# A change to a kernel

A Trainium2 kernel in raw Bass. Each change is traced through the code before it is run; then its result is given, and at the end why.

## The inputs

From the reference program:

~~~python
kernel_name = 'mk_perceiver_d4_seqx_r8_e424c1'
~~~

The reference program's inputs, by name, type and shape:

~~~text
x: float32 [2, 128, 256]
ctx_2048: float32 [2, 2048, 256]
mask_BxS2_ik0: int32 [2, 2048]
mask_Bx1xSxS_fk0: float32 [2, 1, 128, 128]
mask_BxS2_ff1: float32 [2, 2048]
L0_xattn_Wq: float32 [256, 256]
L0_xattn_Wg: float32 [256, 256]
L0_xattn_bg: float32 [256]
L0_xattn_Wkv: float32 [512, 256]
L0_xattn_Wo: float32 [256, 256]
L0_attn_Wq: float32 [256, 256]
L0_attn_bq: float32 [256]
L0_attn_Wk: float32 [256, 256]
L0_attn_bk: float32 [256]
L0_attn_Wv: float32 [256, 256]
L0_attn_bv: float32 [256]
L0_attn_Wo: float32 [256, 256]
L0_attn_bo: float32 [256]
L0_ffn_W1: float32 [1024, 256]
L0_ffn_W2: float32 [256, 1024]
L0_ffn_W3: float32 [1024, 256]
L1_xattn_Wq: float32 [256, 256]
L1_xattn_bq: float32 [256]
L1_xattn_Wk: float32 [256, 256]
L1_xattn_bk: float32 [256]
L1_xattn_Wv: float32 [256, 256]
L1_xattn_bv: float32 [256]
L1_xattn_Wo: float32 [256, 256]
L1_xattn_bo: float32 [256]
L1_xattn_ln_gamma: float32 [256]
L1_xattn_ln_beta: float32 [256]
L1_xattn_residual_scale: float32 []
L1_attn_w_qkv: float32 [256, 6144]
L1_attn_w_o: float32 [2048, 256]
L1_ffn_weight: float32 [256, 256]
L1_ffn_norm_weight: float32 [256]
L2_xattn_Wq: float32 [256, 256]
L2_xattn_Wk: float32 [256, 256]
L2_xattn_Wv: float32 [256, 256]
L2_xattn_Wo: float32 [256, 256]
L2_xattn_gate: float32 [1, 32, 1, 1]
L2_attn_wq_a: float32 [256, 64]
L2_attn_q_a_norm_w: float32 [64]
L2_attn_wq_b: float32 [64, 2048]
L2_attn_wkv_a: float32 [256, 128]
L2_attn_kv_a_norm_w: float32 [64]
L2_attn_wkv_b: float32 [64, 2048]
L2_attn_wo: float32 [1024, 256]
L2_ffn_W_up: float32 [1024, 256]
L2_ffn_b_up: float32 [1024]
L2_ffn_W_down: float32 [128, 1024]
L2_ffn_b_down: float32 [128]
L2_ffn_W_q: float32 [1024, 128]
L2_ffn_keys: float32 [8, 45, 2, 64]
L2_ffn_down_embed: float32 [2048, 128]
L2_ffn_up_embed: float32 [2048, 256]
L3_xattn_Wq: float32 [256, 256]
L3_xattn_bq: float32 [256]
L3_xattn_Wk: float32 [256, 256]
L3_xattn_bk: float32 [256]
L3_xattn_Wv: float32 [256, 256]
L3_xattn_bv: float32 [256]
L3_xattn_Wqf: float32 [64, 16]
L3_xattn_Wkf: float32 [64, 16]
L3_xattn_Wo: float32 [256, 256]
L3_xattn_bo: float32 [256]
L3_attn_Wq: float32 [256, 256]
L3_attn_Wk: float32 [256, 256]
L3_attn_Wv: float32 [256, 256]
L3_attn_Wo: float32 [256, 256]
L3_ffn_gate_w: float32 [256, 64]
L3_ffn_bias: float32 [64]
L3_ffn_w_gate: float32 [64, 256, 96]
L3_ffn_w_up: float32 [64, 256, 96]
L3_ffn_w_down: float32 [64, 96, 256]
L3_ffn_ws_gate: float32 [256, 96]
L3_ffn_ws_up: float32 [256, 96]
L3_ffn_ws_down: float32 [96, 256]
~~~

## The kernel

This version passes the check below. Parts that the changes do not touch are left out, as marked.

~~~python
from contextlib import ExitStack
import numpy as np
import concourse.bass as bass
from concourse import mybir
ALU = mybir.AluOpType
ACT = mybir.ActivationFunctionType
AX = mybir.AxisListType.X
F32 = mybir.dt.float32
BF16 = mybir.dt.bfloat16
I32 = mybir.dt.int32
U32 = mybir.dt.uint32
P = 128
B = 2
D = 256
KC = D // P
T = B * P
S2 = 2048
NT = S2 // P
# ... lines 19 to 25 left out
def rope_small():
    inv = 1.0 / 10000.0 ** (np.arange(0, 8, 2, dtype=np.float32) / 8)
# ... lines 28 to 32 left out
def rope_yarn():
# ... lines 34 to 45 left out
    inv = inter * (1.0 - keep) + extra * keep
# ... lines 47 to 51 left out
def constants():
    i = np.arange(P)
    eye = np.eye(P, dtype=np.float32)
    cos8, sin8 = rope_small()
    cy, sy = rope_yarn()
    return {
        "ident": eye,
        "minus_half": np.full((P, 2 * B), -0.5, np.float32),
        "ones": np.ones((P, P), np.float32),
        "first_row": np.broadcast_to(i[:, None] == 0, (P, P)).astype(np.float32),
        "block16": (i[:, None] // 16 == i[None, :] // 16).astype(np.float32),
        "head16": (i[:, None] // 16 == np.arange(8)[None, :]).astype(np.float32),
        "head8": (i[:, None] // 8 == np.arange(16)[None, :]).astype(np.float32),
        "pair64": (i[:, None] // 64 == np.arange(34)[None, :] // 17).astype(np.float32),
        "causal": np.where(i[:, None] >= i[None, :], 0.0, NEG_LARGE).astype(np.float32),
        "before": (i[:, None] < i[None, :]).astype(np.float32),
        "of_trio": (i[:, None] % 32 // 8 == np.arange(1, 4)[None, :]).astype(np.float32),
        "first_of_32": (i[:, None] % 32 == 0).astype(np.float32),
        "hadamard": hadamard(P),
        "decay": np.exp(-np.arange(P, dtype=np.float32) / P)[:, None].astype(np.float32),
# ... lines 72 to 77 stand in the diff
    k, n = w.shape[0] // P, w.shape[1]
    return w.reshape(k, P, n).transpose(1, 0, 2).reshape(P, k * n)
def every_row(v):
    v = np.asarray(v).reshape(1, -1)
    return np.broadcast_to(v, (P, v.shape[1]))
def per_channel(v):
# ... lines 84 to 92 left out
class Fields:
    def __init__(self, widths):
        self.at, n = {}, 0
        for name, w in widths:
            self.at[name] = (n, w)
            n += w
        self.n = n
# ... lines 100 to 102 left out
class Layer:
    def __init__(self, env, name):
        self.env, self.nc, self.name = env, env.nc, name
        self.stack, self.sems = ExitStack(), []
        self.n = env.layers_begun
        env.layers_begun += 1
    def sb(self, name, shape, dt=F32):
        return self.stack.enter_context(self.nc.sbuf_tensor(f"{self.name}_{name}", shape, dt))
    def bank(self, name):
        return self.stack.enter_context(self.nc.psum_tensor(f"{self.name}_bank_{name}", [P, 512], F32))
    def banks(self, name, n):
        return self.stack.enter_context(self.nc.psum_tensor(f"{self.name}_banks_{name}", [P, n * 512], F32))
    def sem(self, name):
        s = self.nc.alloc_semaphore(f"{self.name}_{name}")
        self.sems.append(s)
        return s
    def begin(self, eng):
        if self.n:
            eng.wait_ge(self.env.s_layer, self.n)
        if self.n >= 2:
            eng.wait_ge(self.env.s_cleared, self.n - 1)
        eng.sem_inc(self.env.s_begun, 1)
# ... lines 125 to 131 left out
        self.env.previous_sems = self.sems
class Chain:
    def __init__(self, eng, sem):
        self.eng, self.sem, self.n = eng, sem, 0
    def __call__(self, ins):
        self.n += 1
        ins.then_inc(self.sem, 1)
        self.eng.wait_ge(self.sem, self.n)
class InvSqrt:
    def __init__(self, L, name, n=B):
        self.L, self.n = L, n
        self.sum, self.out = L.sb(f"{name}_plus_eps", [P, n]), L.sb(f"{name}_inv_sqrt", [P, n])
        self.s_sum, self.s_out = L.sem(f"{name}_plus_eps_ready"), L.sem(f"{name}_inv_sqrt_ready")
    def vector(self, dve, value, eps):
        self.L.nc.vector.tensor_scalar(self.sum[:, :], value, eps, None, ALU.add).then_inc(self.s_sum, 1)
        dve.wait_ge(self.s_out, 1)
# ... lines 148 to 151 left out
class Head:
    def __init__(self, L, bank):
        self.L, self.bank = L, bank
        self.xn = L.sb("xn", [P, B, D])
        self.xT = L.sb("xT", [P, KC, T])
        self.stats = L.sb("ln_stats", [P, B, 6])
        self.mv = L.sb("ln_mv", [P, B, 2])
        self.rstd = InvSqrt(L, "ln_var")
        self.s_norm = L.sem("normed")
        self.s_turn = L.sem("xn_turned")
        self.s_xT = L.sem("xT_ready")
    def vector(self, dve, chain):
        nc, x = self.L.nc, self.L.env.x
        for b in range(B):
            i = nc.vector.bn_stats(self.stats[:, b, :], x[:, b, :])
        chain(i)
        for b in range(B):
            i = nc.vector.bn_aggr(self.mv[:, b, :], self.stats[:, b, :])
        chain(i)
        self.rstd.vector(dve, self.mv[:, :, 1], LN_EPS)
        for b in range(B):
            nc.vector.tensor_scalar(self.xn[:, b, :], x[:, b, :], self.mv[:, b, 0:1], self.rstd.out[:, b:b + 1],
                                    ALU.subtract, ALU.mult).then_inc(self.s_norm, 1)
    def gpsimd(self, pool):
        self.rstd.gpsimd(pool)
    def tensor(self, pe, idle=0):
        idle_products(self.L, self.bank, idle)
        turn(self.L, pe, self.bank, self.xn, self.s_norm, B, self.s_turn)
    def scalar(self, act):
        act.wait_ge(self.s_turn, 1)
        self.L.nc.scalar.activation(self.xT[:, :, :].rearrange("p k t -> p (k t)"), self.bank[:, :],
                                    ACT.Copy).then_inc(self.s_xT, 1)
def idle_products(L, bank, n):
    ident = L.env.const("ident")
    for _ in range(n):
        L.nc.tensor.matmul(bank[:, 0:P], ident, ident, start=True, stop=True)
def turn(L, pe, bank, src, s_src, count, s_done):
    nc, ident = L.nc, L.env.const("ident")
# ... lines 190 to 195 left out
class Tail:
    def __init__(self, L, y, bank_t, bank_o, wo, bias=None, ys=B):
        self.L, self.y, self.bank_t, self.bank_o, self.wo, self.bias, self.ys = L, y, bank_t, bank_o, wo, bias, ys
        self.yT = L.sb("yT", [P, KC, T])
        self.s_y = L.sem("y_ready")
        self.s_turn = L.sem("y_turned")
        self.s_yT = L.sem("yT_ready")
        self.s_out = L.sem("out_ready")
    def tensor(self, pe):
        nc = self.L.nc
        turn(self.L, pe, self.bank_t, self.y, self.s_y, self.ys, self.s_turn)
        idle_products(self.L, self.bank_o, 3)
        pe.wait_ge(self.s_yT, 1)
        for b in range(B):
            for k in range(KC):
                i = nc.tensor.matmul(self.bank_o[:, b * D:(b + 1) * D], self.yT[:, k, b * P:(b + 1) * P],
                                     self.wo[:, k * D:(k + 1) * D], start=(k == 0), stop=(k == KC - 1))
        i.then_inc(self.s_out, 1)
    def scalar(self, act):
        act.wait_ge(self.s_turn, 1)
        self.L.nc.scalar.activation(self.yT[:, :, :].rearrange("p k t -> p (k t)"), self.bank_t[:, :],
                                    ACT.Copy).then_inc(self.s_yT, 1)
    def vector(self, dve, chain):
        nc, x = self.L.nc, self.L.env.x[:, :, :].rearrange("p b d -> p (b d)")
        if self.bias is not None:
            xb = self.L.env.x
            chain(nc.vector.tensor_tensor(xb[:, :, :], xb[:, :, :],
                                          self.bias.unsqueeze(1).to_broadcast([P, B, D]), ALU.add))
        dve.wait_ge(self.s_out, 1)
        nc.vector.tensor_tensor(x, x, self.bank_o[:, :], ALU.add).then_inc(self.L.env.s_layer, 1)
def project_T(L, bank, w, xT, n_out=KC, cols=T):
    for m in range(n_out):
        for k in range(KC):
            i = L.nc.tensor.matmul(bank[:, m * cols:(m + 1) * cols], w[:, k, m * P:(m + 1) * P], xT[:, k, :],
                                   start=(k == 0), stop=(k == KC - 1))
    return i
# ... lines 232 to 238 left out
class LinearRead:
    VW = P + 1
    def __init__(self, L, banks, qf, y, ys_scale=None):
        self.L, self.banks, self.qf, self.y = L, banks, qf, y
        self.kvd = L.sb("kv_blocks", [P, B, KC, P + 8])
        self.ksum = L.sb("k_sum", [P, B, KC, 1])
        self.z = L.sb("z", [P, B, D // 16])
        self.s_kvd, self.s_att = L.sem("kv_blocks_ready"), L.sem("attended")
    def blocks(self, dve, chain, b):
        nc, const = self.L.nc, self.L.env.const
# ... lines 249 to 254 left out
            i = nc.vector.tensor_scalar(self.kvd[:, b, c, P:P + 8], const("head16"), self.ksum[:, b, c, :], None, ALU.mult)
        i.then_inc(self.s_kvd, 1)
    def tensor(self, pe):
        for b in range(B):
            pe.wait_ge(self.s_kvd, b + 1)
            for c in range(KC):
                i = self.L.nc.tensor.matmul(self.banks[b][:, c * (P + 8):(c + 1) * (P + 8)],
                                            self.qf[:, c, b * P:(b + 1) * P], self.kvd[:, b, c, :], start=True, stop=True)
            i.then_inc(self.s_att, 1)
    def divide(self, dve, chain, b, eps):
        nc = self.L.nc
        dve.wait_ge(self.s_att, b + 1)
        o = self.banks[b][:, 0:KC * (P + 8)].rearrange("p (c n) -> p c n", c=KC)
        chain(nc.vector.tensor_scalar(self.z[:, b, :].rearrange("p (c h) -> p c h", c=KC), o[:, :, P:P + 8], eps, None, ALU.add))
        chain(nc.vector.reciprocal(self.z[:, b, :], self.z[:, b, :]))
        yb = self.y[:, b, :].rearrange("p (h e) -> p h e", e=16)
        for c in range(KC):
            i = nc.vector.tensor_tensor(yb[:, c * 8:(c + 1) * 8, :], o[:, c, 0:P].rearrange("p (h e) -> p h e", e=16),
                                        self.z[:, b, c * 8:(c + 1) * 8].unsqueeze(2).to_broadcast([P, 8, 16]), ALU.mult)
        return i
L0X = Fields([("Wk", KC * D), ("Wq", KC * D), ("Wg", KC * D), ("Wv", KC * D), ("Wo", KC * D), ("bg", D)])
def pack_L0X(i):
    wk, wv = np.split(i["L0_xattn_Wkv"].T, 2, 1)
# ... lines 278 to 280 left out
def layer_L0X(env):
    L = Layer(env, "L0X")
    nc, w = env.nc, env.weights("L0X")
    wq = w("Wq").rearrange("p (k n) -> p k n", k=KC)
    wg = w("Wg").rearrange("p (k n) -> p k n", k=KC)
    wk, wv = (w(n).rearrange("p (k n) -> p k n", k=KC) for n in ("Wk", "Wv"))
    VW = LinearRead.VW
    bank_x, bank_q, bank_g = L.bank("xT"), L.bank("q_and_summary1"), L.bank("g_and_summary0")
    bank_k = [L.bank(f"k{j}") for j in range(3)]
    bank_m = [L.bank(f"moments{b}") for b in range(B)]
    bank_s = [bank_g, bank_q]
    head = Head(L, bank_x)
    y = L.sb("y", [P, B, D])
    tail = Tail(L, y, bank_x, bank_k[0], w("Wo"))
    qmin, qexp, qf = L.sb("qmin", [P, KC * T]), L.sb("qexp", [P, KC * T]), L.sb("qf", [P, KC, T])
    gate = L.sb("gate", [P, B, D])
    NB = 3
# ... lines 298 to 303 left out
    read = LinearRead(L, bank_s, qf, y)
    s_chain = L.sem("dve_chain")
    s_q, s_g, s_qmin, s_qexp, s_gt, s_gp, s_qf = (L.sem(n) for n in (
        "q_done", "g_done", "qmin_ready", "qexp_ready", "gate_tanh", "gpre_ready", "q_features"))
    s_k, s_kmin, s_kexp, s_kf, s_ks = (L.sem(n) for n in ("k_done", "kmin_ready", "kexp_ready", "k_features", "k_summed"))
    s_m, s_mT, s_sum = L.sem("moments_step"), L.sem("moments_copied"), L.sem("summary_done")
# ... lines 310 to 417 left out
        chain = Chain(dve, s_chain)
# ... lines 419 to 476 left out
    L = Layer(env, "L0A")
    nc, w = env.nc, env.weights("L0A")
    wq, wk, wv = (w(n).rearrange("p (k n) -> p k n", k=KC) for n in ("Wq", "Wk", "Wv"))
    VW = LinearRead.VW
    bank_x, bank_q, bank_k, bank_v = L.bank("xT"), L.bank("q"), L.bank("k"), L.bank("v")
    bank_s = [L.bank(f"summary{b}") for b in range(B)]
    bank_e = [L.bank(f"early{j}") for j in range(2)]
    head = Head(L, bank_x)
    y = L.sb("y", [P, B, D])
    tail = Tail(L, y, bank_q, bank_k, w("Wo"), bias=w("bo"))
    qf, kf = L.sb("q_feature", [P, KC, T]), L.sb("k_feature", [P, B, D])
    vo = L.sb("v_ones", [P, B, KC, VW])
    read = LinearRead(L, bank_s, qf, y)
    s_chain, s_q, s_k, s_v, s_kv, s_sum = (L.sem(n) for n in
                                           ("dve_chain", "q_done", "k_done", "v_done", "k_and_v_ready", "summary_done"))
# ... lines 492 to 535 left out
        chain = Chain(dve, s_chain)
# ... lines 537 to 553 left out
        qd = qf[:, :, :].rearrange("p c (b t) -> p (c b) t", b=B)
# ... lines 555 to 568 left out
    L = Layer(env, "L0F")
# ... lines 570 to 572 left out
    bank_x = L.bank("xT")
    bank_g, bank_u = ([L.bank(f"{n}{j}") for j in range(2)] for n in ("gate", "up"))
    bank_o = L.bank("out")
    head = Head(L, bank_x)
    e, r, h = L.sb("tanh", [P, 2, 512]), L.sb("sig", [P, 2, 512]), L.sb("hidden", [P, HC, T])
    wa, wb = L.sb("w2_a", [P, HC, D]), L.sb("w2_b", [P, HC, D])
    s_chain, s_w, s_wc, s_fly, s_g, s_u, s_e, s_h, s_o = (L.sem(n) for n in (
        "dve_chain", "w2_rows_done", "w2_copied", "butterfly_step", "gate_done", "up_done", "tanh_ready", "hidden_ready", "out_done"))
# ... lines 581 to 618 left out
        env.early.first_values = bank_w[1][:, :]
# ... lines 620 to 655 left out
        chain = Chain(dve, s_chain)
# ... lines 657 to 681 left out
    L = Layer(env, "L1X")
    nc, w = env.nc, env.weights("L1X")
    wq, wk, wv = (w(n).rearrange("p (k n) -> p k n", k=KC) for n in ("Wq", "Wk", "Wv"))
    NH, HD, CLIP = 16, 16, 50.0
# ... lines 686 to 688 left out
    bank_p, bank_o = L.bank("proj"), L.bank("read")
    bank_q, bank_v, bank_x = (pair_s[j][:, 0:512] for j in range(NPAIR))
# ... lines 691 to 693 left out
    head = Head(L, bank_x)
    y = L.sb("y", [P, B, D])
    tail = Tail(L, y, bank_q, bank_v, w("Wo"))
    qT = L.sb("qT", [P, KC, T])
    qd = L.sb("q_blocks", [P, KC, B, 8, P])
    kT, vop = early.kT, early.vop
# ... lines 700 to 703 left out
    rden = L.sb("inv_den", [P, B, NH])
# ... lines 705 to 707 left out
    (s_chain, s_mask, s_q, s_qT, s_cl, s_p, s_o, s_keep, s_oc, s_ot) = (L.sem(n) for n in (
        "dve_chain", "mask_loaded", "q_done", "qT_ready", "clipped_ready", "probs_ready", "read_step", "mask_ready",
        "readT_copied", "read_turned"))
    s_k, s_kc, s_v, s_vc = early.s_k, early.s_kc, early.s_v, early.s_vc
    s_qd = [L.sem(f"q_blocks_of_{b}_ready") for b in range(B)]
    s_s = [L.sem(f"scores_done_half{half}") for half in range(2)]
# ... lines 714 to 717 left out
    per = 2 * NT
# ... lines 719 to 737 left out
        def scores(n):
            b, t = divmod(n, NT)
            if n:
                pe.wait_ge(s_cl, 2 * n - 1)
            for c in range(KC):
                for r in range(4):
                    lo, at = 32 * r, (r % 2) * 512 + c * 2 * P
                    rhs = qd[lo:lo + 32, c, b, 2 * r:2 * r + 2, :].rearrange("p h t -> p (h t)")
                    i = nc.tensor.matmul(pair_s[(2 * n + r // 2) % NPAIR][:, at:at + 2 * P],
                                         kT[b][lo:lo + 32, c, t * P:(t + 1) * P], rhs, start=True, stop=True)
                    if c == KC - 1:
                        i.then_inc(s_s[r // 2], 1)
# ... lines 750 to 770 left out
                i = nc.tensor.transpose(bank_p[:, j * P:(j + 1) * P], oT[:, j * P:(j + 1) * P], env.const("ident"))
# ... lines 772 to 852 left out
        chain = Chain(dve, s_chain)
# ... lines 854 to 873 left out
        def divide(b):
            dve.wait_ge(s_ot, b + 1)
            o = bank_p[:, :].rearrange("p (h e) -> p h e", e=32)
            chain(nc.vector.tensor_scalar(rden[:, b, :], o[:, :, HD], 1e-8, None, ALU.add))
            chain(nc.vector.reciprocal(rden[:, b, :], rden[:, b, :]))
            nc.vector.tensor_tensor(y[:, b, :].rearrange("p (h e) -> p h e", h=NH), o[:, :, 0:HD],
                                    rden[:, b, :].unsqueeze(2).to_broadcast([P, NH, HD]), ALU.mult).then_inc(tail.s_y, 1)
# ... lines 881 to 913 left out
HG = 4
NG = 16 // HG
L1A = Fields([("group0", 3 * HG * KC * P), ("w_o", 16 * D)])
def head_group(i, g):
    wt = i["L1_attn_w_qkv"].reshape(KC, P, 3, 16, P)[:, :, :, g * HG:(g + 1) * HG]
# ... lines 919 to 923 left out
def layer_L1A(env):
    L = Layer(env, "L1A")
    nc, w = env.nc, env.weights("L1A")
    SCALE = P ** -0.5
    bank_x, bank_o = L.bank("xT"), L.bank("out")
    bank_qk = [L.bank(f"qk{j}") for j in range(2)]
    bank_v, bank_c = L.bank("v"), (L.bank("colsum"), bank_x)
    bank_s = [L.bank(f"scores{j}") for j in range(2)]
    head = Head(L, bank_x)
# ... lines 933 to 937 left out
    ex, pn = L.sb("exp", [P, 2, HG, P]), L.sb("probs", [P, 2, HG, P])
    mx, nmx, rsum, rinv = (L.sb(n, [P, 2, HG]) for n in ("max", "neg_max", "row_sum", "inv_sum"))
    s_load = [L.sem(f"group{g}_loaded") for g in range(1, NG)]
    s_chain, s_qk, s_qkc, s_v, s_vc, s_s, s_nm, s_e, s_pn, s_c, s_val, s_out = (L.sem(n) for n in (
        "dve_chain", "qk_done", "qk_copied", "v_done", "v_copied", "scores_done", "neg_max_ready", "exp_ready",
        "probs_ready", "colsum_done", "values_scaled", "out_done"))
    units = [(g, b) for g in range(NG) for b in range(B)]
# ... lines 945 to 947 left out
        at = ((part * HG + h) * KC + k) * P
# ... lines 949 to 983 left out
        def scores(u):
            g, b = units[u]
            pe.wait_ge(s_qkc, (g + 1) * HG)
            if u >= 2:
                pe.wait_ge(s_e, u - 1)
            for h in range(HG):
                i = nc.tensor.matmul(bank_s[u % 2][:, h * P:(h + 1) * P], qk[:, g % 2, h, b * P:(b + 1) * P],
                                     qk[:, g % 2, h, T + b * P:T + (b + 1) * P], start=True, stop=True)
            i.then_inc(s_s, 1)
# ... lines 993 to 1027 left out
        env.context.first_values = bank_s[0][:, :]
# ... lines 1029 to 1036 left out
    def _(act):
# ... lines 1038 to 1045 left out
        def exps(u):
# ... lines 1047 to 1049 left out
            for h in range(HG):
                i = nc.scalar.activation(ex[:, u % 2, h, :], bank_s[u % 2][:, h * P:(h + 1) * P], ACT.Exp,
                                         bias=nmx[:, u % 2, h:h + 1], scale=SCALE, accum_out=rsum[:, u % 2, h:h + 1])
# ... lines 1053 to 1063 left out
    def _(dve):
        L.begin(dve)
        chain = Chain(dve, s_chain)
# ... lines 1067 to 1072 left out
        def maxima(u):
            dve.wait_ge(s_s, u + 1)
            if u >= 2:
                dve.wait_ge(s_e, u - 1)
            chain(nc.vector.tensor_reduce(mx[:, u % 2, :], bank_s[u % 2][:, :].rearrange("p (h t) -> p h t", h=HG), AX, ALU.max))
            nc.vector.tensor_scalar(nmx[:, u % 2, :], mx[:, u % 2, :], -SCALE, None, ALU.mult).then_inc(s_nm, 1)
# ... lines 1079 to 1108 left out
def layer_L1F(env):
    L = Layer(env, "L1F")
    nc, w = env.nc, env.weights("L1F")
    QP, QN, EPS_SCALE = 127.0, -128.0, 1e-5
    bank_x, bank_m, bank_w, bank_o = L.bank("xT"), L.bank("max"), L.bank("wsum"), L.bank("out")
    context, bank_e = env.context, [L.bank(f"context{j}") for j in range(4)]
    K0 = L1X_LATE + L1A_HEAD
    head = Head(L, bank_x)
    xr, sq = L.sb("x_rms", [P, B, D]), L.sb("squares", [P, B, D])
    ms = L.sb("mean_square", [P, B])
    inv = InvSqrt(L, "mean_square")
# ... lines 1120 to 1123 left out
    wt, wq = L.sb("w_scaled", [P, KC * D]), L.sb("w_ternary", [P, KC, D], BF16)
    xqT = L.sb("xqT", [P, KC, T], BF16)
    s_chain, s_wabs, s_wsum, s_ms, s_am, s_mT, s_row, s_top, s_xq, s_turn, s_xqT, s_wq, s_out = (L.sem(n) for n in (
# ... lines 1127 to 1135 left out
    def _(pe):
        L.begin(pe)
        pe.wait_ge(s_wabs, 1)
        nc.tensor.matmul(bank_w[:, 0:1], env.const("ones"), wsum[:, :], start=True, stop=True).then_inc(s_wsum, 1)
# ... lines 1140 to 1143 left out
        nc.tensor.transpose(bank_m[0:1, 0:P], amax[:, :], env.const("ident")).then_inc(s_mT, 1)
        pe.wait_ge(s_row, 1)
        nc.tensor.matmul(bank_m[:, 0:1], env.const("ones")[0:1, :], row[:, :], start=True, stop=True).then_inc(s_top, 1)
# ... lines 1147 to 1165 left out
    def _(act):
# ... lines 1167 to 1175 left out
        nc.scalar.activation(xqT[:, :, :].rearrange("p k t -> p (k t)"), bank_x[:, :], ACT.Copy).then_inc(s_xqT, 1)
        context.copy_values(act, bank_e[0][:, :], 0, 3)
    @block.vector
    def _(dve):
        L.begin(dve)
        chain = Chain(dve, s_chain)
# ... lines 1182 to 1202 left out
        nc.vector.tensor_scalar(inv.sum[:, :], ms[:, :], 1e-6, None, ALU.add).then_inc(inv.s_sum, 1)
# ... lines 1204 to 1206 left out
        dve.wait_ge(inv.s_out, 1)
        for b in range(B):
            i = nc.vector.scalar_tensor_tensor(out=xr[:, b, :], in0=head.xn[:, b, :], scalar=inv.out[:, b:b + 1],
# ... lines 1210 to 1212 left out
        nc.vector.tensor_reduce(ext[:, 0:1], flat, AX, ALU.max)
        chain(nc.vector.tensor_reduce(ext[:, 1:2], flat, AX, ALU.min))
# ... lines 1215 to 1217 left out
        nc.vector.tensor_reduce(row[:, :], bank_m[0:1, 0:P], AX, ALU.max).then_inc(s_row, 1)
        dve.wait_ge(s_top, 1)
        chain(nc.vector.tensor_scalar(top[:, :], bank_m[:, 0:1], EPS_SCALE, None, ALU.max))
        chain(nc.vector.reciprocal(xinv[:, :], top[:, :]))
        chain(nc.vector.tensor_scalar(flat, flat, xinv[:, 0:1], QP, ALU.mult, ALU.mult))
        chain(nc.vector.tensor_scalar(flat, flat, QP, QN, ALU.min, ALU.max))
        nc.vector.tensor_scalar(flat, flat, ROUND, ROUND, ALU.add, ALU.subtract).then_inc(s_xq, 1)
        chain(nc.vector.tensor_scalar(osc[:, :], top[:, :], 1.0 / QP, wsc[:, 0:1], ALU.mult, ALU.mult))
        dve.wait_ge(s_out, 1)
        x = env.x[:, :, :].rearrange("p b d -> p (b d)")
# ... lines 1228 to 1329 stand in the diff
def trio_columns(w):
    out = np.zeros((w.shape[0], 3, 4, 4, 8), w.dtype)
    for h in range(32):
        c, g, j = trio(h)
        out[:, c, g, j + 1, :] = w[:, 8 * h:8 * h + 8]
    return out.reshape(w.shape[0], 3 * P)
def pack_L2X(i):
    wk = i["L2_xattn_Wk"]
    return [tiles(i["L2_xattn_Wq"]), tiles(wk), tiles(trio_columns(wk)), tiles(i["L2_xattn_Wv"]), tiles(i["L2_xattn_Wo"]),
# ... lines 1339 to 1341 left out
def layer_L2X(env):
    L = Layer(env, "L2X")
    nc, w = env.nc, env.weights("L2X")
    wq, wk, wkp, wv = (w(n).rearrange("p (k n) -> p k n", k=KC) for n in ("Wq", "Wk", "Wkp", "Wv"))
    NH, HD, NC, NG = 32, 8, 3, 4
    TRIO = 3 * P
    VW, SCALE = HD + 1, HD ** -0.5
# ... lines 1349 to 1351 left out
    bank_o = L.bank("read")
    head = Head(L, ring[2])
    y = L.sb("y", [P, B, D])
    tail = Tail(L, y, ring[0], ring[1], w("Wo"))
    maskt = L.sb("mask", [P, B * TRIO])
    q, k = L.sb("q", [P, B, D]), L.sb("k", [P, B, D])
    tmp = L.sb("rope_tmp", [P, B, D])
    kT = L.sb("self_kT", [P, NC, B, P])
# ... lines 1360 to 1362 left out
    parts, mx = L.sb("max_parts", [P, 3, NG, 4]), L.sb("max", [P, 3 * NG])
# ... lines 1364 to 1377 left out
    tg, inv, ya = L.sb("tanh_gate", [P, NH]), L.sb("inv_den", [P, 3 * NG]), L.sb("out_part", [P, 3 * NG * HD])
# ... lines 1379 to 1384 left out
    (s_chain, s_set, s_mask, s_tg, s_qkv, s_qro, s_kro, s_svc, s_qr, s_kr, s_qt, s_kt, s_qml, s_qm, s_kTc,
     s_ss, s_st, s_sd, s_se, s_sturn, s_spT, s_so, s_soc, s_f, s_ft, s_mx, s_mt, s_qx, s_p, s_e, s_o, s_oc, s_sot, s_ot,
     s_sy, s_y) = (L.sem(n) for n in names)
# ... lines 1388 to 1394 left out
    def heads(c):
        return 2 if c == 2 else 3
    def head_at(c, g, j):
        return 12 * c + heads(c) * g + j
    def width(s):
# ... lines 1400 to 1405 left out
    before = [NG * sum(sets[:s]) for s in range(NSTG + 1)]
# ... lines 1407 to 1425 left out
    at = {}
    class Turns:
        def __init__(self):
            self.uses = []
# ... lines 1430 to 1445 left out
    def _(pe):
        L.begin(pe)
        turns = Turns()
        ident = env.const("ident")
# ... lines 1450 to 1512 left out
        def read(s, t):
# ... lines 1514 to 1686 left out
        chain = Chain(dve, s_chain)
# ... lines 1688 to 1833 left out
    L = Layer(env, "L2F")
# ... lines 1835 to 1837 left out
    (bank_p0, bank_p1), (bank_x, bank_h) = ([pr[:, j * 512:(j + 1) * 512] for j in range(2)] for pr in pair)
    bank_k = L.bank("keys")
    bank_s = [L.bank(f"sim{j}") for j in range(3)]
    bank_v, bank_kv = bank_s[2], bank_s[0:2]
    bank_e1 = bank_kv[1]
    head = Head(L, bank_x)
    xn, xT = head.xn, head.xT
# ... lines 1845 to 1852 left out
    qT = [beside_gather(r, at, RH * P).rearrange("p (j t) -> p j t", j=RH) for r, at in ((2, 0), (3, 1024))]
# ... lines 1854 to 1864 left out
    ze, wt = L.sb("z_exp", [P, 3, TOP]), L.sb("expert_weight", [P, 3, TOP])
# ... lines 1866 to 1881 left out
    NH, VW, NPAIR = 16, VW3, 8
# ... lines 1883 to 2451 left out
def layer_L2A(env):
# ... lines 2453 to 2491 left out
    def _(pe):
# ... lines 2493 to 2516 left out
        def scores(n):
            g, b = units[n]
            pe.wait_ge(s_qc, 2 * g + 2)
            pe.wait_ge(s_qn, 2 * g + 2)
            pe.wait_ge(s_kc, 4 * g + 4)
            pe.wait_ge(s_kr, 2 * (g // 2) + 2)
            if n >= 2:
                pe.wait_ge(s_e, n - 1)
            for u in range(G):
                h = g * G + u
                for part, q in enumerate((qT, qr)):
                    i = nc.tensor.matmul(bank_s[n % 2][:, u * P:(u + 1) * P], q[:, h, b * P:(b + 1) * P],
                                         kT[:, h, b * P:(b + 1) * P], start=(part == 0), stop=(part == 1))
            i.then_inc(s_s, 1)
# ... lines 2531 to 2539 left out
        def read(n):
            g, b = units[n]
            pe.wait_ge(s_pT, n + 1)
            if n:
                pe.wait_ge(s_oc, n)
            for u in range(G):
                h, lo = g * G + u, (u % 2) * LAT
                i = nc.tensor.matmul(bank_o[lo:lo + LAT, (u // 2) * P:(u // 2 + 1) * P], v[:, b, h * LAT:(h + 1) * LAT],
                                     pT[:, n % 2, u * P:(u + 1) * P], start=True, stop=True)
                if u >= 2:
                    i.then_inc(s_o, 1)
# ... lines 2551 to 2593 left out
    def _(act):
        L.begin(act)
        def spread_rope(half):
            for u in range(2):
                lo = LAT * (1 - u)
# ... lines 2599 to 2606 left out
        def copy(n):
            act.wait_ge(s_t, n + 1)
            if n >= 2:
                act.wait_ge(s_o, 2 * (n - 1))
            nc.scalar.activation(pT[:, n % 2, :], bank_t[:, :], ACT.Copy).then_inc(s_pT, 1)
# ... lines 2612 to 2617 left out
        nc.scalar.activation(lT[:, :], bank_o[:, 0:T], ACT.Copy).then_inc(s_lT, 1)
# ... lines 2619 to 2624 left out
        for n in range(NU):
# ... lines 2626 to 2628 left out
            for u in range(G):
                i = nc.scalar.activation(ex[:, n % 2, u, :], bank_s[n % 2][:, u * P:(u + 1) * P], ACT.Exp,
                                         bias=nmx[:, n % 2, u:u + 1], accum_out=rsum[:, n % 2, u:u + 1])
            i.then_inc(s_e, 1)
# ... lines 2633 to 2638 left out
    def _(dve):
# ... lines 2640 to 2646 left out
        nc.vector.tensor_scalar(inv.sum[:, :], ms[:, :, :].rearrange("p b m -> p (b m)"), 1.0 / LAT, 1e-6,
                                ALU.mult, ALU.add).then_inc(inv.s_sum, 1)
# ... lines 2649 to 2657 left out
        dve.wait_ge(inv.s_out, 1)
# ... lines 2659 to 2666 left out
        def rotate(j):
            dve.wait_ge(s_q, 2 * j + 2)
            nc.vector.tensor_tensor(qT[:, 2 * j:2 * j + 2, :].rearrange("p u (b t) -> p u b t", b=B),
                                    bank_q[j % 2][:, :].rearrange("p (u b t) -> p u b t", u=2, b=B), cos_r,
                                    ALU.mult).then_inc(s_qc, 1)
# ... lines 2672 to 2675 left out
        def copy_v(n):
            half, b = divmod(n, 2)
            dve.wait_ge(s_v, n + 1)
            nc.vector.tensor_copy(v[:, b, half * 512:(half + 1) * 512], bank_t[:, :]).then_inc(s_vc, 1)
        def maxima(n):
            dve.wait_ge(s_s, n + 1)
            if n >= 2:
                dve.wait_ge(s_e, n - 1)
            nc.vector.tensor_reduce(nmx[:, n % 2, :], bank_s[n % 2][:, :].rearrange("p (h t) -> p h t", h=G), AX, ALU.max,
                                    negate=True).then_inc(s_nm, 1)
        def normalise(n):
            dve.wait_ge(s_e, n + 1)
            chain(nc.vector.reciprocal(rinv[:, n % 2, :], rsum[:, n % 2, :]))
            if n >= 2:
                dve.wait_ge(s_t, n - 1)
            nc.vector.tensor_tensor(pn[:, n % 2, :, :], ex[:, n % 2, :, :],
                                    rinv[:, n % 2, :].unsqueeze(2).to_broadcast([P, G, P]), ALU.mult).then_inc(s_pn, 1)
        def copy_read(n):
            g, b = units[n]
            dve.wait_ge(s_o, 2 * (n + 1))
# ... lines 2696 to 2703 left out
        for n in range(NU):
            normalise(n)
            if n + 1 < NU:
                maxima(n + 1)
# ... lines 2708 to 2711 left out
        copy_read(NU - 1)
        dve.wait_ge(s_out, 1)
        x = env.x[:, :, :].rearrange("p b d -> p (b d)")
        nc.vector.tensor_tensor(x, x, bank_y[:, :], ALU.add).then_inc(env.s_layer, 1)
    L.close()
L3A = Fields([("Wq", KC * D), ("Wk", KC * D), ("Wv", KC * D), ("Wo", KC * D)])
def pack_L3A(i):
    return [tiles(i[f"L3_attn_W{n}"].T) for n in "qkvo"]
def layer_L3A(env):
# ... lines 2721 to 2735 stand in the diff
        L.begin(sp)
        env.issue_prefetch(sp)
# ... lines 2738 to 2786 stand in the diff
KEEP_GROUPS, KEEP = 4, 6
CAP = 2 * (T * KEEP // NEXP)
PER = 4
NPAIR, SEAT = PER // 2, 64
NJOB = NEXP // PER
JOBW = PER * KC * 2 * FE + PER * D
NOBODY = -1000.0
L3F = Fields([("gate_w", KC * NEXP), ("bias", NEXP), ("s_gate_up", KC * 2 * FE), ("s_down", D), ("seats", CAP)])
def pack_L3F(i):
    p = "L3_ffn_"
    return [tiles(i[p + "gate_w"]), every_row(i[p + "bias"]), tiles(np.concatenate([i[p + "ws_gate"], i[p + "ws_up"]], 1)),
            full(i[p + "ws_down"]), every_row(np.arange(CAP, dtype=np.float32) + np.float32(NOBODY))]
def expert_jobs(i):
# ... lines 2800 to 2802 left out
    down = np.zeros((NJOB, P, PER, D), np.float32)
# ... lines 2804 to 2806 left out
def layer_L3F(env):
# ... lines 2808 to 2811 left out
    bank_x, bank_r, bank_y = L.bank("xT_and_hiddenT"), L.bank("router_and_weightsT"), L.bank("y")
# ... lines 2813 to 2819 left out
    sel, comb, tot = L.sb("chosen", [P, B, NEXP]), L.sb("combine", [P, B, NEXP]), L.sb("weight_sum", [P, B])
    seat = L.sb("seat", [P, B, NEXP])
    NB = 3
# ... lines 2823 to 2836 left out
    (s_chain, s_r, s_re, s_sel, s_rank, s_clear, s_here, s_share, s_ga, s_xg, s_gu, s_e, s_a, s_h, s_t, s_hT, s_st, s_sT, s_o, s_eo,
     s_ys, s_y, s_parts) = (L.sem(n) for n in names)
# ... lines 2839 to 2841 left out
    def _(sp):
        L.begin(sp)
        env.issue_prefetch(sp)
        for j in range(NJOB):
            if j >= NR:
                sp.wait_ge(s_o, j - NR + 1)
            sp.dma_start(ring[:, j % NR, :], env.dram["L3F_experts"][j]).then_inc(s_w[j % NR], 16)
    @block.tensor
    def _(pe):
        L.begin(pe)
        ident = env.const("ident")
# ... lines 2853 to 2877 left out
        def turn_hidden(n):
# ... lines 2879 to 2883 left out
            i.then_inc(s_t, 1)
# ... lines 2885 to 2932 left out
        for b in range(B):
            i = nc.tensor.matmul(bank_y[:, b * D:(b + 1) * D], hT[:, b * P:(b + 1) * P], w("s_down"), start=(b == 0), stop=False,
                                 skip_group_check=True)
# ... lines 2936 to 3108 left out
class EarlyKeys:
    def __init__(self, env, stack):
        self.env, self.nc = env, env.nc
        self.kept = ExitStack()
        self.kT = [env.kept.enter_context(env.nc.sbuf_tensor("L1X_kT0", [P, KC, S2], F32)),
                   self.kept.enter_context(env.nc.sbuf_tensor("L1X_kT1", [P, KC, S2], F32))]
        self.s_k, self.s_kc, self.s_v, self.s_vc, self.s_ones = (stack.enter_context(env.nc.semaphore(f"L1X_{n}")) for n in (
            "keys_done", "keys_copied", "values_done", "values_copied", "values_ones_set"))
    def open_values(self):
        self.vop = self.kept.enter_context(self.env.nc.sbuf_tensor("L1X_v_ones", [P, NT, 16 * 17 + 32 - 17], F32))
# ... lines 3119 to 3157 left out
class ContextOfLayer2:
    NH, VW = 32, 9
    WKP = SLOT - KC * 3 * P
    def __init__(self, env, stack):
        self.env, self.nc = env, env.nc
        self.s_ck, self.s_ckc, self.s_cv, self.s_cvc, self.s_ones, self.s_wk, self.s_wv = (
            stack.enter_context(env.nc.semaphore(f"L2X_{n}")) for n in (
                "ck_done", "ck_copied", "cv_done", "cv_copied", "cv_ones_set", "wk_loaded_early", "wv_loaded_early"))
        kT = env.early.kT[0]
        self.cT = [kT[:, 0, :], kT[:, 1, :]]
        self.wk = env.slots[1][:, self.WKP:SLOT].rearrange("p (k n) -> p k n", k=KC)
# ... lines 3169 to 3221 left out
    def const(self, name):
        return self.cf.view(self.consts, name)
# ... lines 3224 to 3307 left out
~~~

## The check

Each version is built for the chip and then run in the instruction-level simulator with its race detector on. The run must end, and the outputs must be finite and agree with the reference within bounds. A version can fail by a data race, a semaphore race, a deadlock, NaN or inf, wrong values, a read of memory that it has not written, or a refusal by the build. The simulator fills memory that was never written with NaN and refuses most reads of bytes that still belong to an earlier tile.

## Change 1, to the kernel above

~~~diff
--- before.py
+++ after.py
@@ -72,6 +72,7 @@
         "decay_row": np.broadcast_to(np.exp(-np.arange(P, dtype=np.float32) / P), (P, P)),
         "cos8": cos8, "sin8": sin8,
         "cos_tok": np.concatenate([cy, cy], 1), "sin_tok": np.concatenate([-sy, sy], 1),
+        "quarter_of_twin": np.where(i[:, None] // 16 % 2 == np.arange(2)[None, :], 0.25, 0.0).astype(np.float32),
         "eight": np.broadcast_to(np.arange(8, dtype=np.float32), (P, 8)),
     }
 def tiles(w):
@@ -1228,102 +1229,6 @@
         nc.vector.scalar_tensor_tensor(out=x, in0=bank_o[:, :], scalar=osc[:, 0:1], in1=x, op0=ALU.mult,
                                        op1=ALU.add).then_inc(env.s_layer, 1)
     L.close()
-class SmallAttention:
-    G = 4
-    def __init__(self, L, width, bank_s, bank_t, bank_o, mask):
-        self.L, self.w, self.HT, self.NH = L, width, P // width, D // width
-        self.bank_s, self.bank_t, self.bank_o, self.mask = bank_s, bank_t, bank_o, mask
-        self.per = self.NH // self.G
-        self.units = B * self.per
-        self.qT, self.kT = L.sb("self_qT", [P, KC, T]), L.sb("self_kT", [P, KC, T])
-        self.qd = L.sb("self_q_blocks", [P, B, KC, self.HT, P])
-        self.vo = L.sb("self_v_ones", [P, B, self.NH, width + 1])
-        self.e, self.pT = L.sb("self_exp", [P, 3, self.G, P]), L.sb("self_probsT", [P, 2, self.G * P])
-        self.mx, self.inv = L.sb("self_minus_max", [P, 3, self.G]), L.sb("self_inv_den", [P, self.NH])
-        self.s_qd, self.s_qd1, self.s_s, self.s_free, self.s_d, self.s_e, self.s_t, self.s_pT, self.s_o = (L.sem(n) for n in (
-            "q_blocks_ready", "q_blocks_of_1_ready", "self_scores_done", "self_scores_taken", "self_max_ready", "self_exp_ready",
-            "self_turned", "self_probsT_ready", "self_read_step"))
-    def query_blocks(self, eng, b, c, s_done):
-        ht = self.HT
-        sel = self.L.env.const("head16")
-        eng.tensor_tensor(self.qd[:, b, c, :, :], self.qT[:, c, b * P:(b + 1) * P].unsqueeze(1).to_broadcast([P, ht, P]),
-                          sel.unsqueeze(2).to_broadcast([P, ht, P]), ALU.mult).then_inc(s_done, 1)
-    def tensor(self, pe, s_vc):
-        nc, G = self.L.nc, self.G
-        def scores(m):
-            b, g = divmod(m, self.per)
-            if b == 0 and g % 2 == 0:
-                pe.wait_ge(self.s_qd, g // 2 + 1)
-            if b and g == 0:
-                pe.wait_ge(self.s_qd1, KC)
-            if m >= 2:
-                pe.wait_ge(self.s_free, m - 1)
-            for h in range(G):
-                c, j = divmod(g * G + h, self.HT)
-                i = nc.tensor.matmul(self.bank_s[m % 2][:, h * P:(h + 1) * P], self.qd[:, b, c, j, :],
-                                     self.kT[:, c, b * P:(b + 1) * P], start=True, stop=True)
-            i.then_inc(self.s_s, 1)
-        def turn_exp(m):
-            pe.wait_ge(self.s_e, m + 1)
-            if m >= 2:
-                pe.wait_ge(self.s_pT, m - 1)
-            for h in range(G):
-                i = nc.tensor.transpose(self.bank_t[m % 2][:, h * P:(h + 1) * P], self.e[:, m % 3, h, :], self.L.env.const("ident"))
-            i.then_inc(self.s_t, 1)
-        def read(m):
-            b, g = divmod(m, self.per)
-            if m == 0:
-                pe.wait_ge(s_vc, 1)
-            pe.wait_ge(self.s_pT, m + 1)
-            for h in range(G):
-                at = (g * G + h) * (self.w + 1)
-                i = nc.tensor.matmul(self.bank_o[b][:, at:at + self.w + 1], self.pT[:, m % 2, h * P:(h + 1) * P],
-                                     self.vo[:, b, g * G + h, :], start=True, stop=True)
-            i.then_inc(self.s_o, 1)
-        for m in range(2):
-            scores(m)
-        for m in range(self.units):
-            if m + 2 < self.units:
-                scores(m + 2)
-            turn_exp(m)
-            if m:
-                read(m - 1)
-        read(self.units - 1)
-    def scalar(self, act):
-        nc = self.L.nc
-        def copy(m):
-            act.wait_ge(self.s_t, m + 1)
-            if m >= 2:
-                act.wait_ge(self.s_o, m - 1)
-            nc.scalar.activation(self.pT[:, m % 2, :], self.bank_t[m % 2][:, :], ACT.Copy).then_inc(self.s_pT, 1)
-        for m in range(self.units):
-            act.wait_ge(self.s_d, m + 1)
-            for h in range(self.G):
-                i = nc.scalar.activation(self.e[:, m % 3, h, :], self.e[:, m % 3, h, :], ACT.Exp, bias=self.mx[:, m % 3, h:h + 1])
-            i.then_inc(self.s_e, 1)
-            if m:
-                copy(m - 1)
-        copy(self.units - 1)
-    def vector(self, dve, chain, m):
-        nc, G = self.L.nc, self.G
-        b = m // self.per
-        dve.wait_ge(self.s_s, m + 1)
-        if m >= 3:
-            dve.wait_ge(self.s_t, m - 2)
-        s = self.e[:, m % 3, :, :]
-        nc.vector.scalar_tensor_tensor(out=s, in0=self.bank_s[m % 2][:, :].rearrange("p (h k) -> p h k", h=G),
-                                       scalar=self.w ** -0.5, in1=self.mask(b).unsqueeze(1).to_broadcast([P, G, P]),
-                                       op0=ALU.mult, op1=ALU.add).then_inc(self.s_free, 1)
-        dve.wait_ge(self.s_free, m + 1)
-        chain(nc.vector.tensor_reduce(self.mx[:, m % 3, :], s, AX, ALU.max))
-        nc.vector.tensor_scalar(self.mx[:, m % 3, :], self.mx[:, m % 3, :], -1.0, None, ALU.mult).then_inc(self.s_d, 1)
-    def finish(self, dve, chain, b, y):
-        nc = self.L.nc
-        dve.wait_ge(self.s_o, (b + 1) * self.per)
-        o = self.bank_o[b][:, 0:self.NH * (self.w + 1)].rearrange("p (h e) -> p h e", h=self.NH)
-        chain(nc.vector.reciprocal(self.inv[:, :], o[:, :, self.w]))
-        return nc.vector.tensor_tensor(y[:, b, :].rearrange("p (h e) -> p h e", h=self.NH), o[:, :, 0:self.w],
-                                       self.inv[:, :].unsqueeze(2).to_broadcast([P, self.NH, self.w]), ALU.mult)
 L2X = Fields([("Wq", KC * D), ("Wk", KC * D), ("Wkp", KC * 3 * P), ("Wv", KC * D), ("Wo", KC * D), ("gate", 32)])
 def trio(h):
     return (h // 12, h % 12 // 3, h % 3) if h < 24 else (2, (h - 24) // 2, (h - 24) % 2)
@@ -2721,15 +2626,27 @@
     L = Layer(env, "L3A")
     nc, w = env.nc, env.weights("L3A")
     wq, wk, wv = (w(n).rearrange("p (k n) -> p k n", k=KC) for n in ("Wq", "Wk", "Wv"))
+    NH, HW, G, RG = 16, 16, 4, 32
     bank_x, bank_v = L.bank("xT"), L.bank("v")
-    bank_s, bank_t, bank_o = ([L.bank(f"{n}{j}") for j in range(2)] for n in ("scores", "turn", "read"))
+    bank_s = [L.bank(f"scores{j}") for j in range(2)] + [bank_x]
+    bank_t, bank_o = ([L.bank(f"{n}{j}") for j in range(2)] for n in ("turn", "read"))
+    bank_q, bank_k = bank_t
     head = Head(L, bank_x)
     y = L.sb("y", [P, B, D])
     tail = Tail(L, y, bank_x, bank_v, w("Wo"))
-    at = SmallAttention(L, 16, bank_s, bank_t, bank_o, lambda b: env.const("causal"))
-    s_chain, s_q, s_k, s_v, s_qc, s_kc, s_vc = (L.sem(n) for n in ("dve_chain", "q_done", "k_done", "v_done", "q_copied", "k_copied",
-                                                                   "v_copied"))
+    qz, kT = L.sb("q_of_twin", [P, 2, KC, T]), L.sb("kT", [P, KC, T])
+    vo = L.sb("v_ones", [P, B, NH, HW + 1])
+    ident16, causal16 = L.sb("ident_bf16", [P, P], BF16), L.sb("causal_bf16", [P, P], BF16)
+    e, pT = L.sb("exp", [P, 3, G, P]), L.sb("probsT", [P, 2, G * P])
+    nmx, inv = L.sb("minus_max", [P, 3, G]), L.sb("inv_den", [P, NH])
+    names = ("dve_chain", "mask_ready", "q_done", "k_done", "v_done", "q0_copied", "q1_copied", "k_copied", "v_copied", "scores_done",
+             "max_ready", "exp_ready", "turned", "probsT_ready", "read_done")
+    (s_chain, s_mask, s_q, s_k, s_v, s_q0, s_q1, s_kc, s_vc, s_s, s_m, s_e, s_t, s_pT, s_o) = (L.sem(n) for n in names)
+    units = [(b, r) for b in range(B) for r in range(P // RG)]
+    NU, NS = len(units), len(bank_s)
     env.prefetch(L, "L3F")
+    def heads(r):
+        return [(8 * c + 2 * r + u, c, u) for c in range(KC) for u in range(2)]
     block = env.block
     @block.sync
     def _(sp):
@@ -2738,49 +2655,115 @@
     @block.tensor
     def _(pe):
         L.begin(pe)
+        def masked_scores(n):
+            b, r = units[n]
+            bank, lo = bank_s[n % NS], RG * r
+            if n >= NS:
+                pe.wait_ge(s_e, n - NS + 1)
+            nc.tensor.matmul(bank[:, :].rearrange("p (h k) -> p h k", h=G), ident16[:, :],
+                             causal16[:, :].unsqueeze(1).to_broadcast([P, G, P]), start=True, stop=False, skip_group_check=True)
+            for j, (h, c, u) in enumerate(heads(r)):
+                i = nc.tensor.matmul(bank[:, j * P:(j + 1) * P], qz[lo:lo + RG, u, c, b * P:(b + 1) * P],
+                                     kT[lo:lo + RG, c, b * P:(b + 1) * P], start=False, stop=True, skip_group_check=True)
+            i.then_inc(s_s, 1)
+        def turn_exp(n):
+            pe.wait_ge(s_e, n + 1)
+            if n >= 2:
+                pe.wait_ge(s_pT, n - 1)
+            for j in range(G):
+                i = nc.tensor.transpose(bank_t[n % 2][:, j * P:(j + 1) * P], e[:, n % 3, j, :], env.const("ident"))
+            i.then_inc(s_t, 1)
+        def read(n):
+            b, r = units[n]
+            pe.wait_ge(s_pT, n + 1)
+            for j, (h, c, u) in enumerate(heads(r)):
+                i = nc.tensor.matmul(bank_o[b][:, h * (HW + 1):(h + 1) * (HW + 1)], pT[:, n % 2, j * P:(j + 1) * P], vo[:, b, h, :],
+                                     start=True, stop=True)
+            i.then_inc(s_o, 1)
         env.wait_weights(pe, "L3A")
         head.tensor(pe, 7)
         pe.wait_ge(head.s_xT, 1)
-        project_T(L, bank_t[0], wq, head.xT).then_inc(s_q, 1)
-        project_T(L, bank_t[1], wk, head.xT).then_inc(s_k, 1)
+        project_T(L, bank_q, wq, head.xT).then_inc(s_q, 1)
+        project_T(L, bank_k, wk, head.xT).then_inc(s_k, 1)
         project(L, bank_v, wv, head.xT).then_inc(s_v, 1)
-        pe.wait_ge(s_kc, 1)
-        at.tensor(pe, s_vc)
+        pe.wait_ge(s_mask, 2)
+        pe.wait_ge(s_q0, 1)
+        pe.wait_ge(s_q1, 1)
+        pe.wait_ge(s_kc, KC)
+        for n in range(NS):
+            masked_scores(n)
+        pe.wait_ge(s_vc, 1)
+        for n in range(NU):
+            turn_exp(n)
+            if n + NS < NU:
+                masked_scores(n + NS)
+            if n:
+                read(n - 1)
+        read(NU - 1)
         tail.tensor(pe)
     @block.gpsimd
     def _(pool):
         L.begin(pool)
         head.gpsimd(pool)
+        nc.gpsimd.tensor_copy(ident16[:, :], env.const("ident")).then_inc(s_mask, 1)
+        nc.gpsimd.tensor_copy(causal16[:, :], env.const("causal")).then_inc(s_mask, 1)
         L.clear_previous(pool)
-        pool.wait_ge(s_qc, 1)
-        for c in range(KC):
-            at.query_blocks(nc.gpsimd, 1, c, at.s_qd1)
     @block.scalar
     def _(act):
         L.begin(act)
         head.scalar(act)
+        act.wait_ge(s_q, 1)
+        nc.scalar.activation(qz[:, 1, :, :].rearrange("p c t -> p (c t)"), bank_q[:, :], ACT.Copy,
+                             scale=env.const("quarter_of_twin")[:, 1:2]).then_inc(s_q1, 1)
         act.wait_ge(s_k, 1)
-        nc.scalar.activation(at.kT[:, :, :].rearrange("p c t -> p (c t)"), bank_t[1][:, :], ACT.Copy).then_inc(s_kc, 1)
-        at.scalar(act)
+        nc.scalar.activation(kT[:, 1, :], bank_k[:, T:2 * T], ACT.Copy).then_inc(s_kc, 1)
+        act.wait_ge(s_v, 1)
+        nc.scalar.activation(vo[:, :, :, 0:HW], bank_v[:, :].rearrange("p (b h e) -> p b h e", b=B, h=NH), ACT.Copy).then_inc(s_vc, 1)
+        for n in range(NU):
+            act.wait_ge(s_m, n + 1)
+            if n >= 3:
+                act.wait_ge(s_t, n - 2)
+            for j in range(G):
+                i = nc.scalar.activation(e[:, n % 3, j, :], bank_s[n % NS][:, j * P:(j + 1) * P], ACT.Exp, bias=nmx[:, n % 3, j:j + 1])
+            i.then_inc(s_e, 1)
         tail.scalar(act)
     @block.vector
     def _(dve):
         L.begin(dve)
         chain = Chain(dve, s_chain)
-        nc.vector.memset(at.vo[:, :, :, 16:17], 1.0)
+        nc.vector.memset(vo[:, :, :, HW:HW + 1], 1.0)
         head.vector(dve, chain)
         dve.wait_ge(s_q, 1)
-        nc.vector.tensor_copy(at.qT[:, :, :].rearrange("p c t -> p (c t)"), bank_t[0][:, :]).then_inc(s_qc, 1)
-        dve.wait_ge(s_qc, 1)
-        for c in range(KC):
-            at.query_blocks(nc.vector, 0, c, at.s_qd)
-        dve.wait_ge(s_v, 1)
-        nc.vector.tensor_copy(at.vo[:, :, :, 0:16], bank_v[:, :].rearrange("p (b h e) -> p b h e", b=B, h=16)).then_inc(s_vc, 1)
-        for m in range(at.units):
-            at.vector(dve, chain, m)
-            if m == at.per + 1:
-                at.finish(dve, chain, 0, y).then_inc(tail.s_y, 1)
-        at.finish(dve, chain, 1, y).then_inc(tail.s_y, 1)
+        nc.vector.tensor_scalar(qz[:, 0, :, :].rearrange("p c t -> p (c t)"), bank_q[:, :], env.const("quarter_of_twin")[:, 0:1], None,
+                                ALU.mult).then_inc(s_q0, 1)
+        dve.wait_ge(s_k, 1)
+        nc.vector.tensor_copy(kT[:, 0, :], bank_k[:, 0:T]).then_inc(s_kc, 1)
+        def maxima(n):
+            dve.wait_ge(s_s, n + 1)
+            if n >= 3:
+                dve.wait_ge(s_e, n - 2)
+            nc.vector.tensor_reduce(nmx[:, n % 3, :], bank_s[n % NS][:, :].rearrange("p (h k) -> p h k", h=G), AX, ALU.max,
+                                    negate=True).then_inc(s_m, 1)
+        def copy(n):
+            dve.wait_ge(s_t, n + 1)
+            if n >= 2:
+                dve.wait_ge(s_o, n - 1)
+            nc.vector.tensor_copy(pT[:, n % 2, :], bank_t[n % 2][:, :]).then_inc(s_pT, 1)
+        def divide(b):
+            dve.wait_ge(s_o, (b + 1) * NU // B)
+            o = bank_o[b][:, 0:NH * (HW + 1)].rearrange("p (h e) -> p h e", h=NH)
+            chain(nc.vector.reciprocal(inv[:, :], o[:, :, HW]))
+            nc.vector.tensor_tensor(y[:, b, :].rearrange("p (h e) -> p h e", h=NH), o[:, :, 0:HW],
+                                    inv[:, :].unsqueeze(2).to_broadcast([P, NH, HW]), ALU.mult).then_inc(tail.s_y, 1)
+        for n in range(NS):
+            maxima(n)
+        for n in range(NU):
+            copy(n)
+            if n + NS < NU:
+                maxima(n + NS)
+            if n == NU // B + 1:
+                divide(0)
+        divide(1)
         tail.vector(dve, chain)
     L.close()
 NEXP, FE, EG, NGROUP = 64, 96, 8, 8
~~~

### Trace

Step 1. Hunks in order.
- `constants()` gains `quarter_of_twin`, shape [128, 2], fp32.
- Class `SmallAttention` goes, with its tiles and nine semaphores.
- `layer_L3A` setup: `bank_s` becomes scores0, scores1, `bank_x`; `bank_q, bank_k = bank_t`; new tiles `qz`, `kT`, `vo`, `ident16`, `causal16`, `e`, `pT`, `nmx`, `inv`; fifteen semaphores.
- Tensor queue: `masked_scores`, `turn_exp`, `read` and their loop.
- Pool: two casts incrementing `s_mask`; the query blocks go.
- Scalar: copies of q twin 1, half of k, and v; exps read straight from PSUM.
- Vector: q twin 0, the other half of k, `maxima`, `copy`, `divide`.

Step 2. Constant and head layout. Row i has weight 0.25 in column u when i // 16 % 2 == u. Width 16 gives 16 ** -0.5 = 0.25, the removed scale. Rows 32r to 32r+31 of chunk c hold heads 8c+2r and 8c+2r+1, and `heads(r)` yields `(8 * c + 2 * r + u, c, u)`. For r=3: heads 6, 7, 14, 15. The other twin's rows in `qz[:, u]` are zero, so contracting 32 rows gives only the wanted head. How dictionary entries get their field widths stands in left-out lines.

Step 3. Banks and space. xT, v, two scores, two turn, two read make eight. The removed 16 KiB `qd` and 2 KiB `qT` outweigh the 4 KiB `qz` and two 256-byte bf16 tiles, so space shrinks. The printed code has no other user of `SmallAttention`.

Step 4. Does the mask survive accumulation? The first matmul has `start=True` over all 512 columns, so it clears and then sets every bit in the bank. The four score matmuls use `start=False` on disjoint 128-column slices, each adding once. The Trainium skill's PSUM page says a matmul without the first flag adds where the bit is set. `ident16.T @ causal16` is the causal matrix, repeated four times by a zero-step read. Row index is query, column is key, matching lhsT = q and rhs = k. Both operands are bf16 in one product and both fp32 in the others, so no product mixes dtypes. `NEG_LARGE` is in a line left out. A value near the fp32 limit could round to infinity in bf16 and give NaN against zeros; the printed lines do not show such a value.

Step 5. Row tiles in one bank. Could two row tiles write one bank together? In unit n all four score matmuls have the same `lo`, and the mask matmul uses all rows, so it occupies that row group too. Unit n+1 has another `lo` but another bank. The same bank returns three units later, behind `pe.wait_ge(s_e, n - NS + 1)`, which needs exps that read the earlier result. No overlap of row tiles remains.

Step 6. `bank_x` as third scores bank. n=2 writes it after `pe.wait_ge(head.s_xT, 1)`, which the scalar queue raises after reading it. n=5 waits `s_e` >= 3, meaning exps of unit 2 are done; its maxima came earlier since exps wait `s_m`. The tail's turn writes it after turn_exp(7) has waited `s_e` >= 8. Closed.

Step 7. `bank_t` shared with q and k. turn_exp(0) writes `bank_q`: PE has waited `s_q0`, `s_q1`. turn_exp(1) writes `bank_k`: PE has waited `s_kc` >= 2, one increment from each of two engines, and both are needed for 2.

Step 8. Do ACT and DVE read one bank together? ACT waits `s_q` then reads `bank_q`; DVE waits `s_q` then reads `bank_q`. Nothing orders the two reads. The same holds for the halves of `bank_k`. The PSUM page says ScalarE and VectorE reads on one bank and quadrant can collide on silicon, disjoint columns included. No bytes are written by either party, so this is not a race over data; it counts only if the detector tracks read against read banks. It stays open as the main risk.

Step 9. Ones column. DVE memsets `vo[..., 16]`; ACT now writes columns 0 to 15. PE's read follows `s_vc` from ACT only, but PE has also waited `s_q0`, raised by a later DVE instruction on a FIFO queue; several chained DVE instructions lie between. The ACT write is ordered after the memset through `s_q`, itself behind `s_norm`. Disjoint bytes as well.

Step 10. Semaphore walk, NU=8, NS=3.
- `e[n % 3]`: exps(3) waits `s_t` >= 1, turn_exp(0) done; exps(7) waits 5, turn_exp(4).
- `nmx`: maxima(3) waits `s_e` >= 1; maxima(7) waits 5. Right.
- `pT`: copy(2) waits `s_o` >= 1, read(0); copy(7) waits 6, read(5).
- turn_exp(2) waits `s_pT` >= 1, copy(0).
Each reuse is covered by the last reader.

Step 11. Deadlock? PE: scores 0, 1, 2; turn 0; scores 3; turn 1; scores 4; read 0; turn 2; scores 5; read 1. DVE: maxima 0, 1, 2; copy 0; maxima 3; copy 1; maxima 4; copy 2. copy(2) needs read(0), which needs copy(0). Middle: divide(0) comes at n=5 and waits `s_o` >= 4, that is read(3), issued at PE trip 4 after scores(7), which needs `s_e` >= 5; maxima(4) was issued at DVE trip 1. PE trip 6 needs `s_pT` >= 5, copy(4), already past. Last: divide(1) waits 8, given by read(7) after copy(7). It drains.

Step 12. `bank_o`: divide(0) reads bank 0 while PE writes bank 1, reads 4 onward; different banks. `inv` is reused by divide(1) on the same engine after divide(0), with chained waits between. The tail writes `bank_v` after `s_vc`.

Step 13. Operands. Pool casts touch SBUF only and keep partitions in place; PE waits `s_mask` 2, both casts. ACT scale is a [128,1] fp32 SBUF operand, which the ScalarE page allows. `tensor_scalar` and `tensor_reduce` each take one PSUM input. lhsT and rhs both start at partition `lo`, one of 0, 32, 64, 96. `qz` is written for both u across all columns, and `kT[:, 0]` and `kT[:, 1]` both before PE's wait.

Step 14. Weighing. No certain fault appears. Possible ones are the read-against-read bank overlap of step 8 and the unseen mask value of step 4. The riskiest new access is scores in `bank_x`, closed by `pe.wait_ge(head.s_xT, 1)` and `pe.wait_ge(s_e, n - NS + 1)`. The forecast is a pass, with a bank conflict as the runner-up.

Verdict before the run: it passes the check (chance of passing: 75 in 100).

### Result

The version failed with a data race.

~~~text
PsumBankConflict: PSUM bank conflict (core 0): Activation READ(L3A_bank_turn0) and the earlier DVE READ(L3A_bank_turn0) both use PSUM bank 4, partitions 0-31, and nothing orders them: the earlier instruction is DVE instruction #1305 and engine Activation is only synchronized with DVE instructions through #1304.
Prior Instruction I-11898 : DVE TensorScalarPtr wait:S[L3A_q_done]>=1 out=[dt.float32@L3A_q_of_twin_set:[[1024, 128], [1, 512]]] in=[dt.float32@L3A_bank_turn0_set:[[512, 128], [1, 512]], dt.float32@consts_set+1235:[[1245, 128], [1, 1]]] op0=AluOpType.mult reverse0=False op1=AluOpType.bypass reverse1=False apply_transpose=False is_tensor_scalar_addr=False is_scalar_tensor_tensor=False is_tensor_tensor_scan=False negate_second_output=False  update:S[L3A_q0_copied]++1
Current Instruction I-11829 : ACT Activation wait:S[L3A_q_done]>=1 out=[dt.float32@L3A_q_of_twin_set+512:[[1024, 128], [1, 512]]] in=[dt.float32@L3A_bank_turn0_set:[[512, 128], [1, 512]], 0, dt.float32@consts_set+1236:[[1245, 128], [1, 1]], 0] func=ActivationFunctionType.Copy  update:S[L3A_q1_copied]++1
~~~

## Trying a fix

Step 8 found it: Activation I-11829 reads `L3A_bank_turn0` for `qz[:, 1]`, unordered with DVE I-11898 (#1305); ACT is synchronized only through #1304. The `bank_k` halves share the slip. ACT has to wait for DVE's `s_q0` and for its first `s_kc`.

~~~diff
--- before.py
+++ after.py
@@ -2714,7 +2714,9 @@
         head.scalar(act)
         act.wait_ge(s_q, 1)
+        act.wait_ge(s_q0, 1)
         nc.scalar.activation(qz[:, 1, :, :].rearrange("p c t -> p (c t)"), bank_q[:, :], ACT.Copy,
                              scale=env.const("quarter_of_twin")[:, 1:2]).then_inc(s_q1, 1)
         act.wait_ge(s_k, 1)
+        act.wait_ge(s_kc, 1)
         nc.scalar.activation(kT[:, 1, :], bank_k[:, T:2 * T], ACT.Copy).then_inc(s_kc, 1)
         act.wait_ge(s_v, 1)
~~~

Each ACT read now follows the DVE read of its bank. The first `s_kc` count can only be DVE's, because ACT's own increment comes after its wait; the total of 2 for PE stays. DVE waits for nothing from ACT between its two copies, so no cycle arises. Exps already follow maxima through `s_m`. The remaining risk is a fault the first one hid, such as the unseen mask value in bf16 or the mixed bf16 and fp32 accumulation. Chance of passing: 86 in 100.

The patched version passed the check.

The pass confirms that ordering ACT's two reads after DVE's clears the conflict; the patched version was not run on a chip. It cures the fault on `bank_q` and, by the code, on `bank_k`, though neither wait was tested alone. It gives up the overlap of the two engines' reads of each bank, while the split of the copies between them stays. The printed code of this layer shows no third place to mend.

## Why change 1 failed

The deciding rule stands in the message and on the Trainium skill's PSUM page: two engines on one bank and quadrant must be ordered, reads against reads included, and disjoint columns do not help.

The removed kernel was safe here because DVE alone read the q projection in `bank_t[0]` and ACT alone read the k projection in `bank_t[1]`.

On silicon the result could be wrong too (not run): the page measured the error and wrong data for overlapping ScalarE and VectorE reads.

The trace in hindsight. Step 8 found the exact pair, then went wrong at "it counts only if the detector tracks read against read banks". The PSUM page, which step 8 itself cites, says that reads against reads raise the collision and return wrong values, so the rule was available before the run. Step 14 then carried an unordered overlap as a "possible" risk beneath a pass, although nothing printed orders the two reads.

The halves of `bank_k`, also named in step 8, are likewise unordered after the same `s_k`. The run stopped at `bank_q` and did not report them; the patched version orders both pairs.

The patched version leaves the mask product of step 4 as it was and passes, so that concern was not borne out.

Step 12 claims "chained waits between" the two uses of `inv`. None is printed: between divide(0)'s last read and divide(1)'s reciprocal come only copy(6), copy(7) and divide(1)'s wait on `s_o`, none of which uses `chain`. That wait on `s_o` orders them: it lies behind copy(7), which the DVE issues after divide(0).

To carry over. When a change lets two engines access one PSUM bank, as in splitting its evacuation between ScalarE and VectorE behind the same semaphore, treat the two accesses as a conflict, reads included, unless waits order one after the other or they touch different banks or different 32-partition quadrants; disjoint columns do not help.
